# A change to a kernel

A Trainium2 kernel in raw Bass. Each change is traced through the code before it is run; then its result is given, and at the end why.

## The inputs

The reference program's inputs, by name, type and shape:

~~~text
x: float32 [16, 128, 256]
ctx_2048: float32 [16, 128, 256]
L0_xattn_Wh: float32 [2, 128, 128]
L0_xattn_wg_w: float32 [256, 256]
L0_xattn_wo_w: float32 [256, 256]
L0_xattn_gn_gamma: float32 [256]
L0_xattn_gn_beta: float32 [256]
L0_ffn_gate_w: float32 [8, 256]
L0_ffn_w_gate: float32 [8, 256, 176]
L0_ffn_w_up: float32 [8, 256, 176]
L0_ffn_w_down: float32 [8, 176, 256]
L0_ffn_shgate_w: float32 [256]
L0_ffn_shw_gate: float32 [256, 352]
L0_ffn_shw_up: float32 [256, 352]
L0_ffn_shw_down: float32 [352, 256]
L1_xattn_theta_w: float32 [64, 128]
L1_xattn_theta_b: float32 [64]
L1_xattn_phi_w: float32 [64, 128]
L1_xattn_phi_b: float32 [64]
L1_xattn_g_w: float32 [64, 128]
L1_xattn_g_b: float32 [64]
L1_xattn_ln_gamma: float32 [64, 256]
L1_xattn_ln_beta: float32 [64, 256]
L1_xattn_out_w: float32 [128, 64]
L1_xattn_out_b: float32 [128]
L1_ffn_w_gate: float32 [1024, 256]
L1_ffn_w_up: float32 [1024, 256]
L1_ffn_w_down: float32 [256, 1024]
~~~

## The kernel

This version passes the check below. Parts that the changes do not touch are left out, as marked.

~~~python
from contextlib import ExitStack
import concourse.bass as bass
from concourse import mybir
ALU = mybir.AluOpType
ACT = mybir.ActivationFunctionType
AX = mybir.AxisListType
F32 = mybir.dt.float32
F32R = mybir.dt.float32r
BF16 = mybir.dt.bfloat16
P = 128
NB = 16
D = 256
DC = D // P
HEADS, HD = 2, 128
NE, HE, HS = 8, 176, 352
HID = NE * HE + HS
NCH = -(-HID // P)
CH = [min(P, HID - P * j) for j in range(NCH)]
NROUTE = NE + 1
GT = 4
NG = NB // GT
GN = GT * P
# ... lines 23 to 52 left out
    def sb(self, name, shape, dt=F32, stack=None):
        return (stack or self.stack).enter_context(self.nc.sbuf_tensor(name, shape, dt))
# ... lines 55 to 64 left out
    def __init__(self, core, name, rows=P):
# ... lines 66 to 76 left out
def norm_stats(dve, n, src, t, u, base=0):
    dve.bn_stats(n.stats[:, u], src).then_inc(n.stats_done[u], 1)
def stats_landed(dve, n, t, u, base=0):
    if not isinstance(t, int):
        dve.wait_ge(n.stats_done[u], t + base + 1)
def norm_aggr(dve, n, t, u, eps, base=0):
    if isinstance(t, int):
        dve.wait_ge(n.stats_done[u], t + base + 1)
    dve.bn_aggr(n.mv[:, u], n.stats[:, u]).then_inc(n.mv_done[u], 1)
    dve.wait_ge(n.mv_done[u], t + base + 1)
    dve.wait_ge(n.rstd_done[u], t + base)
    dve.tensor_scalar(n.ve[:, u:u + 1], n.mv[:, u, 1:2], eps, None, ALU.add).then_inc(n.ve_done[u], 1)
def norm_rstd(pool, n, half, t, u, base=0):
    pool.wait_ge(n.ve_done[u], t + base + 1)
    pool.tensor_tensor(n.rstd[:, u:u + 1], n.ve[:, u:u + 1], half[:, u:u + 1], ALU.pow).then_inc(n.rstd_done[u], 1)
def normalise(dve, n, out, src, t, u, base=0):
    dve.wait_ge(n.rstd_done[u], t + base + 1)
    dve.tensor_scalar(out, src, n.mv[:, u, 0:1], n.rstd[:, u:u + 1], ALU.subtract, ALU.mult).then_inc(n.h_done[u], 1)
def program(nc, a, out, upto="all"):
    with ExitStack() as stack:
        whole = Core(nc, stack)
        bank = [stack.enter_context(nc.psum_tensor(f"bank{i}", [P, 512], F32)) for i in range(8)]
        x = whole.sb("x", [P, NB, D])
        ident = whole.sb("ident", [P, P])
        identb = whole.sb("identb", [P, P], BF16)
        half = whole.sb("half", [P, 2])
        kept = whole.sb("kept", [P, NB, D])
        late_w = whole.sb("late_w", [P, 3, IC * D])
        wabs_part = whole.sb("wabs_part", [P, NG, 3])
        late_in = whole.sem("late_in")
        late = (kept, late_w, wabs_part, late_in)
        with ExitStack() as part:
            first_layers(nc, a, Core(nc, part), bank, x, ident, identb, half, late)
        if upto == "B":
            with nc.Block() as block:
                @block.sync
                def _(sp):
                    done = nc.alloc_semaphore(name="done")
                    sp.dma_start(out["x2"], x[:]).then_inc(done, 16)
                    sp.wait_ge(done, 16)
            return
        with ExitStack() as part:
            last_layers(nc, a, out, Core(nc, part), bank, x, ident, half, late)
def first_layers(nc, a, core, bank, x, ident, identb, half, late):
    sb, sem, sem2 = core.sb, core.sem, core.sem2
    h = sb("h", [P, 2, D])
    ln, gn = Norm(core, "ln"), Norm(core, "gn")
    s1 = ExitStack()
    v, late_w, wabs_part, late_in = late
    w = late_w[:, 0:2].rearrange("p i (b d) -> p (i b) d", b=NB // 2)
    w_raw = late_w[:, 2, 0:2 * WSTEP].rearrange("p (u n) -> p u n", u=2)
    ctxT = late_w[:, 2, 2 * WSTEP:2 * WSTEP + 2 * D].rearrange("p (u h s) -> p u h s", u=2, h=HEADS)
    s2 = ExitStack()
    w_hi = sb("w_hi", [P, WPACK], F32R, s2)
    w_lo = sb("w_lo", [P, WPACK], F32R, s2)
    h2_hi = sb("h2_hi", [P, NB, DC, P], F32R, s2)
# ... lines 133 to 139 stand in the diff
    wh = sb("wh", [P, HEADS, HD], F32, s3)
    whT = sb("whT", [P, HEADS, HD], F32, s3)
    whwh = sb("whwh", [P, HEADS, HD], F32, s3)
    wg = sb("wg", [P, DC, D], F32, s3)
    wo = sb("wo", [P, DC, D], F32, s3)
    decayT = sb("decayT", [P, HEADS, P], F32, s3)
    attT = sb("attT", [P, HEADS, P], F32, s3)
    gamma = sb("gamma", [P, D], F32, s3)
    beta = sb("beta", [P, D], F32, s3)
    nmr = sb("nmr", [P, 2], F32, s3)
    router = sb("router", [P, DC, P], F32, s3)
    router_hi = sb("router_hi", [P, DC, P], F32R, s3)
    router_lo = sb("router_lo", [P, DC, P], F32R, s3)
    y = sb("y", [P, 2, D], F32, s3)
    prod = sb("prod", [P, 2, D], F32, s3)
    prodT = sb("prodT", [P, 2, DC, P], F32, s3)
    s3.close()
    s5 = ExitStack()
    silu_g = sb("silu_g", [P, 2, GN], F32, s5)
    act_f = sb("act_f", [P, 2, GN], F32, s5)
    act_hi = sb("act_hi", [P, 2, GN], F32R, s5)
    act_lo = sb("act_lo", [P, 2, GN], F32R, s5)
    gate3 = sb("gate3", [P, NB, 3 * NROUTE], BF16, s5)
    s5.close()
    lgT = v[0:NROUTE, :, 0:P]
    lg = v[:, :, P:P + NROUTE]
# ... lines 166 to 172 stand in the diff
    middle = w[:, :, P + 48:P + 49]
    s2.close()
    s1.close()
    consts_in = sem("consts_in")
    cast_in = sem("cast_in")
    x_in = sem2("x_in")
    ctxT_in = sem2("ctxT_in")
    wraw_in = sem2("wraw_in")
    exponents = sem("exponents")
    wh_ready = sem("wh_ready")
    whwh_done = sem("whwh_done")
    hT_done = sem2("hT_done")
    hT_copied = sem2("hT_copied")
    v_done = sem2("v_done")
    v_copied = sem2("v_copied")
    r_done = sem2("r_done")
    r_copied = sem2("r_copied")
    w_done = sem2("w_done")
    w_copied = sem2("w_copied")
    scored = sem2("scored")
    whi_done = sem2("whi_done")
    wlo_done = sem2("wlo_done")
    att_masked = sem("att_masked")
    att_done = sem("att_done")
    router_split = sem("router_split")
    o_done = sem2("o_done")
    nmr_done = sem2("nmr_done")
    y_done = sem2("y_done")
    yg_done = sem2("yg_done")
    yb_done = sem2("yb_done")
    prod_done = sem2("prod_done")
    prodT_done = sem2("prodT_done")
    prodT_copied = sem2("prodT_copied")
    delta_done = sem2("delta_done")
    x1_done = sem2("x1_done")
    h2T_done = sem2("h2T_done")
    h2hi_done = sem2("h2hi_done")
    h2lo_done = sem2("h2lo_done")
    logitsT_done = sem("logitsT_done")
    logitsT_copied = sem("logitsT_copied")
    logits_done = sem("logits_done")
    routing = sem("routing")
    tanh_done = sem("tanh_done")
    gate3_done = sem("gate3_done")
    gatesT_done = sem("gatesT_done")
    gatesT_copied = sem("gatesT_copied")
    g_done = sem2("g_done")
    u_done = sem2("u_done")
    spread_done = sem2("spread_done")
    silu_done = sem2("silu_done")
    su_done = sem2("su_done")
    act_done = sem2("act_done")
    acthi_done = sem2("acthi_done")
    actlo_done = sem2("actlo_done")
    down_done = sem2("down_done")
    x2_done = sem("x2_done")
    psT, psV, psR, psW = [bank[0], bank[1]], bank[2], bank[3], bank[4]
    psS = [bank[5], bank[6]]
    psO, psPT, psD, psHT = [bank[0], bank[1]], bank[2], bank[3], [bank[4], bank[7]]
    psG, psU, psC, psY = bank[0:2], bank[2:4], bank[4:6], bank[6:8]
    def tokens(ap, g, c):
# ... lines 234 to 245 stand in the diff
            sp.dma_start(entry(x[:], t, u), a["x"].rearrange("(t u) p d -> t u p d", u=2)[bass.ds(t, 1), u].rearrange("o p d -> p (o d)")).then_inc(x_in[u], 16)
        def load_ctxT(t, u):
            sp.wait_ge(ctxT_in[u], 16 * t)
            sp.wait_ge(scored[u], t)
            sp.dma_start(ctxT[:, u], a["ctxT"].rearrange("p (t u) h s -> p t u h s", u=2)[:, bass.ds(t, 1), u].rearrange("p o h s -> p (o h) s")).then_inc(ctxT_in[u], 16)
        steps(sp, NB, [(0, load_x), (2, load_ctxT)])
        for u in range(2):
            sp.wait_ge(wlo_done[u], NB // 2)
        sp.wait_ge(gatesT_copied, 2)
        sp.dma_start(v[:], a["ctx"].rearrange("b p d -> p b d")).then_inc(late_in, 16)
        for i, src in enumerate(("qgate", "qup", "qdown")):
# ... lines 257 to 263 stand in the diff
            dve.wait_ge(x_in[u], 16 * (t + 1))
            dve.wait_ge(ln.h_done[u], t)
            norm_stats(dve, ln, entry(x[:], t, u), t, u)
        def s_aggr(t, u):
            norm_aggr(dve, ln, t, u, LN_EPS)
        def s_h(t, u):
            stats_landed(dve, ln, t + u, 1 - u)
            dve.wait_ge(hT_done[u], t)
            normalise(dve, ln, h[:, u], entry(x[:], t, u), t, u)
        def s_w(t, u):
            dve.wait_ge(w_done[u], t + 1)
            dve.tensor_scalar(entry(w[:], t, u), psW[:, 0:D], 0.0, None, ALU.max).then_inc(w_copied[u], 1)
        steps(dve, NB, [(3, s_w), (0, s_stats), (1, s_h), (0, s_aggr)])
        for u in range(2):
            dve.wait_ge(scored[u], NB // 2)
        for k in range(HEADS):
            dve.tensor_tensor(attT[:, k], psS[k][:, 0:P], decayT[:, k], ALU.mult).then_inc(att_masked, 1)
        dve.wait_ge(att_masked, HEADS)
        dve.scalar_tensor_tensor(out=attT[:], in0=attT[:], scalar=-1.0, in1=attT[:], op0=ALU.mult, op1=ALU.max).then_inc(att_masked, 1)
        dve.wait_ge(att_masked, HEADS + 1)
        dve.tensor_scalar(attT[:], attT[:], 1.0, None, ALU.max).then_inc(att_done, 1)
        def s_h2(t, u):
            dve.wait_ge(h2T_done[u], t)
            if not isinstance(t, int):
                dve.wait_ge(x1_done[u], t + 2)
            normalise(dve, ln, h[:, u], entry(x[:], t, u), t, u, NB // 2)
        def s_prod(t, u):
            stats_landed(dve, ln, t - 1, u, NB // 2)
            dve.wait_ge(yb_done[u], t + 1)
            dve.wait_ge(prodT_done[u], t)
            dve.tensor_tensor(prod[:, u], y[:, u], entry(w[:], t, u), ALU.mult).then_inc(prod_done[u], 1)
        def s_x1(t, u):
            dve.wait_ge(delta_done[u], t + 1)
            dve.tensor_tensor(entry(x[:], t, u), psD[:, 0:D], entry(x[:], t, u), ALU.add).then_inc(x1_done[u], 1)
        def s_stats2(t, u):
            if isinstance(t, int):
                dve.wait_ge(x1_done[u], t + 1)
            norm_stats(dve, ln, entry(x[:], t, u), t, u, NB // 2)
        def s_lo(t, u):
            dve.wait_ge(h2hi_done[u], t + 1)
            dve.tensor_tensor(entry(h2_lo[:], t, u), two(psHT[u]), entry(h2_hi[:], t, u).bitcast(F32),
                              ALU.subtract).then_inc(h2lo_done[u], 1)
        def s_aggr2(t, u):
            norm_aggr(dve, ln, t, u, LN_EPS, NB // 2)
        def s_gstats(t, u):
            dve.wait_ge(o_done[u], t + 1)
            norm_stats(dve, gn, psO[u][:, 0:D], t, u)
        def s_nmr(t, u):
            stats_landed(dve, gn, t + u, 1 - u)
            dve.wait_ge(gn.rstd_done[u], t + 1)
            dve.wait_ge(y_done[u], t)
            dve.scalar_tensor_tensor(out=nmr[:, u:u + 1], in0=gn.mv[:, u, 0:1], scalar=-1.0, in1=gn.rstd[:, u:u + 1],
                                     op0=ALU.mult, op1=ALU.mult).then_inc(nmr_done[u], 1)
        def s_gaggr(t, u):
            norm_aggr(dve, gn, t, u, GN_EPS)
        steps(dve, NB, [(0, s_gstats), (1, s_nmr), (0, s_gaggr), (4, s_x1), (6, s_h2), (4, s_stats2), (2, s_prod), (4, s_aggr2), (7, s_lo)])
        step = [0]
        def then(op):
# ... lines 322 to 337 stand in the diff
        then(dve.tensor_reduce(middle, mine, AX.X, ALU.add))
        then(dve.tensor_tensor(gate[:, :, 0:NE], lg[:, :, 0:NE], middle.to_broadcast([P, NB, NE]), ALU.subtract))
        then(dve.tensor_scalar(gate[:, :, NE:NROUTE], lg[:, :, NE:NROUTE], 0.5, None, ALU.mult))
        dve.wait_ge(tanh_done, 1)
        then(dve.scalar_tensor_tensor(out=gate, in0=gate, scalar=1.0, in1=chosen, op0=ALU.add, op1=ALU.mult))
        for q in range(3):
            part = gate3[:, :, q * NROUTE:(q + 1) * NROUTE]
            then(dve.tensor_copy(part, gate if q == 0 else rest))
            if q < 2:
                then(dve.tensor_tensor(rest, gate if q == 0 else rest, part, ALU.subtract))
# ... lines 348 to 354 stand in the diff
        dve.sem_inc(x2_done, 1)
        def weigh(g, j):
            u, n, m = j % 2, 7 * g + j // 2, CH[j]
            dve.wait_ge(silu_done[u], n + 2)
            dve.wait_ge(u_done[u], n + 1)
            dve.wait_ge(acthi_done[u], n + 1)
            dve.wait_ge(actlo_done[u], n + 1)
            dve.tensor_tensor(act_f[0:m, u], silu_g[0:m, u], psU[u][0:m, :], ALU.mult).then_inc(su_done[u], 1)
            dve.wait_ge(su_done[u], n + 2)
            dve.wait_ge(spread_done[u], n + 1)
            dve.tensor_tensor(act_f[0:m, u], act_f[0:m, u], psC[u][0:m, :], ALU.mult).then_inc(act_done[u], 1)
        def add_down(g):
            dve.wait_ge(down_done[0], 7 * g + 8)
            dve.wait_ge(down_done[1], 7 * g + 8)
            for k in range(2):
                xs = x[:].rearrange("p (g i) d -> p g i d", g=NG)[:, bass.ds(g, 1), 2 * k:2 * k + 2].rearrange("p o i d -> p (o i d)")
                dve.tensor_tensor(xs, psY[k][:, :], xs, ALU.add).then_inc(x2_done, 1)
        def group(g):
            for j in range(2, NCH):
                weigh(g, j)
            dve.wait_ge(late_in, 4 * 16)
            dve.tensor_reduce(wabs_part[:, bass.ds(g, 1)].rearrange("p o i -> p (o i)"),
                              late_w[:].rearrange("p i (g n) -> p g i n", g=NG)[:, bass.ds(g, 1)].rearrange("p o i n -> p (o i) n"),
                              AX.X, ALU.add, apply_absolute_value=True)
        weigh(0, 0)
        weigh(0, 1)
        with dve.Fori(0, NG - 1) as g:
            group(g)
            weigh(g + 1, 0)
            weigh(g + 1, 1)
            add_down(g)
        group(NG - 1)
        add_down(NG - 1)
    @block.gpsimd
    def _(pool):
        pool.dma_start(identb[:], a["ident"]).then_inc(cast_in, 16)
        pool.dma_start(spread[:], a["spread"]).then_inc(cast_in, 16)
        pool.memset(half[:], -0.5).then_inc(exponents, 1)
        pool.wait_ge(exponents, 1)
        def s_rstd(t, u):
            norm_rstd(pool, ln, half, t, u)
        def s_wlo(t, u):
            pool.wait_ge(whi_done[u], t + 1)
            pool.tensor_tensor(entry(w_lo[:].rearrange("p (b n) -> p b n", b=NB), t, u), w_raw[:, u],
                               entry(w_hi[:].rearrange("p (b n) -> p b n", b=NB), t, u).bitcast(F32), ALU.subtract).then_inc(wlo_done[u], 1)
        steps(pool, NB, [(0, s_rstd), (1, s_wlo)])
        pool.wait_ge(router_split, 1)
        pool.tensor_tensor(router_lo[:], router[:], router_hi[:].bitcast(F32), ALU.subtract).then_inc(router_split, 1)
        def s_rstd2(t, u):
            norm_rstd(pool, ln, half, t, u, NB // 2)
        def s_yg(t, u):
            pool.wait_ge(y_done[u], t + 1)
            pool.tensor_tensor(y[:, u], y[:, u], gamma[:], ALU.mult).then_inc(yg_done[u], 1)
        def s_yb(t, u):
            pool.wait_ge(yg_done[u], t + 1)
            pool.tensor_tensor(y[:, u], y[:, u], beta[:], ALU.add).then_inc(yb_done[u], 1)
        def s_grstd(t, u):
            pool.wait_ge(y_done[u], t)
            norm_rstd(pool, gn, half, t, u)
        steps(pool, NB, [(0, s_grstd), (1, s_yg), (5, s_rstd2), (1, s_yb)])
        for u in range(2):
            pool.sem_inc(actlo_done[u], 1)
        def low(g, j):
            u, n, m = j % 2, 7 * g + j // 2, CH[j]
            pool.wait_ge(acthi_done[u], n + 2)
            pool.tensor_tensor(act_lo[0:m, u], act_f[0:m, u], act_hi[0:m, u].bitcast(F32), ALU.subtract).then_inc(actlo_done[u], 1)
        with pool.Fori(0, NG) as g:
            for j in range(NCH):
                low(g, j)
    @block.scalar
    def _(act):
        def s_hT(t, u):
            act.wait_ge(hT_done[u], t + 1)
            act.wait_ge(w_done[u], t)
            act.activation(hT[:, u], two(psT[u]), ACT.Copy).then_inc(hT_copied[u], 1)
        def s_v(t, u):
            act.wait_ge(v_done[u], t + 1)
            act.activation(entry(v[:], t, u), psV[:, 0:D], ACT.Copy).then_inc(v_copied[u], 1)
        def s_r(t, u):
            act.wait_ge(r_done[u], t + 1)
            act.wait_ge(scored[u], t)
            act.activation(r[:, u], two(psR), ACT.Copy).then_inc(r_copied[u], 1)
        def load_wraw(t, u):
            act.wait_ge(wraw_in[u], 16 * t)
            act.wait_ge(wlo_done[u], t)
            act.dma_start(w_raw[:, u], a["wpack"].rearrange("p (t u n) -> p t u n", u=2, n=WSTEP)[:, bass.ds(t, 1), u].rearrange("p o n -> p (o n)")).then_inc(wraw_in[u], 16)
        def s_whi(t, u):
            act.wait_ge(wraw_in[u], 16 * (t + 1))
            act.activation(entry(w_hi[:].rearrange("p (b n) -> p b n", b=NB), t, u), w_raw[:, u], ACT.Copy).then_inc(whi_done[u], 1)
        steps(act, NB, [(0, load_wraw), (1, s_whi), (1, s_v), (1, s_r), (0, s_hT)])
        act.activation(router_hi[:], router[:], ACT.Copy).then_inc(router_split, 1)
        def s_h2hi(t, u):
            act.wait_ge(h2T_done[u], t + 1)
            act.activation(entry(h2_hi[:], t, u), two(psHT[u]), ACT.Copy).then_inc(h2hi_done[u], 1)
        def s_prodT(t, u):
            act.wait_ge(prodT_done[u], t + 1)
            act.wait_ge(delta_done[u], t)
            act.activation(prodT[:, u], two(psPT), ACT.Copy).then_inc(prodT_copied[u], 1)
        def s_y(t, u):
            act.wait_ge(nmr_done[u], t + 1)
            act.wait_ge(prod_done[u], t)
            act.activation(y[:, u], psO[u][:, 0:D], ACT.Identity, bias=nmr[:, u:u + 1],
                           scale=gn.rstd[:, u:u + 1]).then_inc(y_done[u], 1)
# ... lines 458 to 464 stand in the diff
            act.sem_inc(silu_done[u], 1)
            act.sem_inc(acthi_done[u], 1)
        def silu(g, j):
            u, n, m = j % 2, 7 * g + j // 2, CH[j]
            act.wait_ge(g_done[u], n + 1)
            act.wait_ge(su_done[u], n + 1)
            act.activation(silu_g[0:m, u], psG[u][0:m, :], ACT.Silu).then_inc(silu_done[u], 1)
        def high(g, j):
            u, n, m = j % 2, 7 * g + j // 2, CH[j]
            act.wait_ge(act_done[u], n + 2)
            act.wait_ge(down_done[u], n + 1)
            act.activation(act_hi[0:m, u], act_f[0:m, u], ACT.Copy).then_inc(acthi_done[u], 1)
        with act.Fori(0, NG) as g:
            for j in range(NCH):
                silu(g, j)
# ... lines 480 to 486 stand in the diff
        pe.wait_ge(wh_ready, 1)
        def s_T(t, u):
            pe.wait_ge(ln.h_done[u], t + 1)
            pe.wait_ge(hT_copied[u], t)
            for c in range(DC):
                mm = pe.transpose(psT[u][:, c * P:(c + 1) * P], h[:, u, c * P:(c + 1) * P], ident[:])
            mm.then_inc(hT_done[u], 1)
        def s_v(t, u):
            pe.wait_ge(ctxT_in[u], 16 * (t + 1))
            pe.wait_ge(v_copied[1 - u], t + u)
            for k in range(HEADS):
                mm = pe.matmul(psV[:, k * P:(k + 1) * P], ctxT[:, u, k], wh[:, k], start=True, stop=True)
            mm.then_inc(v_done[u], 1)
        def s_r(t, u):
            pe.wait_ge(hT_copied[u], t + 1)
            pe.wait_ge(r_copied[1 - u], t + u)
            for k in range(HEADS):
                mm = pe.matmul(psR[:, k * P:(k + 1) * P], whwh[:, k], hT[:, u, k], start=True, stop=True)
            mm.then_inc(r_done[u], 1)
        def s_w(t, u):
            pe.wait_ge(w_copied[1 - u], t + u)
            for c in range(DC):
                mm = pe.matmul(psW[:, 0:D], hT[:, u, c], wg[:, c], start=(c == 0), stop=(c == DC - 1))
            mm.then_inc(w_done[u], 1)
        def s_score(t, u):
            pe.wait_ge(r_copied[u], t + 1)
            first = isinstance(t, int) and t == 0 and u == 0
            last = isinstance(t, int) and t == NB // 2 - 1 and u == 1
            for k in range(HEADS):
                mm = pe.matmul(psS[k][:, 0:P], ctxT[:, u, k], r[:, u, k], start=first, stop=last, skip_group_check=True)
            mm.then_inc(scored[u], 1)
        steps(pe, NB, [(0, s_T), (1, s_score), (0, s_v), (0, s_r), (0, s_w)], peel=4)
        def s_h2T(t, u):
            pe.wait_ge(ln.h_done[u], t + NB // 2 + 1)
            pe.wait_ge(h2lo_done[u], t)
            for c in range(DC):
                mm = pe.transpose(psHT[u][:, c * P:(c + 1) * P], h[:, u, c * P:(c + 1) * P], ident[:])
            mm.then_inc(h2T_done[u], 1)
        def s_wo(t, u):
            pe.wait_ge(prodT_copied[u], t + 1)
            pe.wait_ge(x1_done[1 - u], t + u)
            for c in range(DC):
                mm = pe.matmul(psD[:, 0:D], prodT[:, u, c], wo[:, c], start=(c == 0), stop=(c == DC - 1))
            mm.then_inc(delta_done[u], 1)
        def s_pT(t, u):
            pe.wait_ge(prod_done[u], t + 1)
            pe.wait_ge(prodT_copied[1 - u], t + u)
            for c in range(DC):
                mm = pe.transpose(psPT[:, c * P:(c + 1) * P], prod[:, u, c * P:(c + 1) * P], ident[:])
            mm.then_inc(prodT_done[u], 1)
        def s_o(t, u):
            pe.wait_ge(y_done[u], t)
            for k in range(HEADS):
                mm = pe.matmul(psO[u][:, k * HD:(k + 1) * HD], attT[:, k], entry(v[:], t, u)[:, k * HD:(k + 1) * HD],
                               start=True, stop=True)
            mm.then_inc(o_done[u], 1)
        for u in range(2):
            pe.wait_ge(v_copied[u], NB // 2)
            pe.wait_ge(w_copied[u], NB // 2)
# ... lines 546 to 572 stand in the diff
            u, n, m = j % 2, 7 * g + j // 2, CH[j]
            pe.wait_ge(act_done[u], n + 1)
            for ps, base, free, done in ((psG, 0, silu_done, g_done), (psU, DC * HID, su_done, u_done)):
                pe.wait_ge(free[u], n + 1)
                i = 0
                for c in range(DC):
                    cols = base + c * HID + j * P
                    for wt, xt in ((w_hi, h2_hi), (w_hi, h2_lo), (w_lo, h2_hi)):
# ... lines 581 to 586 stand in the diff
            u, n, m = j % 2, 7 * g + j // 2, CH[j]
            pe.wait_ge(actlo_done[u], n + 2)
            if j == 0:
                pe.wait_ge(x2_done, 2 * g + 1)
            cols = 2 * DC * HID + j * D
            for i in range(GT):
                for q, (at, wt) in enumerate(((act_hi, w_hi), (act_hi, w_lo), (act_lo, w_hi))):
                    mm = pe.matmul(psY[i // 2][:, (i % 2) * D:(i % 2 + 1) * D], at[0:m, u, i * P:(i + 1) * P], wt[0:m, cols:cols + D],
                                   start=(j == 0 and q == 0 and i % 2 == 0), stop=(j == NCH - 1 and q == 2 and i % 2 == 1),
                                   skip_group_check=True)
# ... lines 597 to 611 stand in the diff
def last_layers(nc, a, out, core, bank, x, ident, half, late):
    sb, sem, sem2 = core.sb, core.sem, core.sem2
    ctxn, late_w, wabs_part, late_in = late
    h = sb("h_late", [P, 2, D])
    ln = Norm(core, "ln_late")
    lnq = Norm(core, "ln_quant")
    thetaw = sb("thetaw", [P, P])
    gphiw = sb("gphiw", [P, P])
    outw = sb("outw", [P, P])
    projb = sb("projb", [P, 2])
    gb = sb("gb", [LAT, 1])
    outb = sb("outb", [P, 1])
    lngamma, lnbeta = (sb(n, [LAT, D]) for n in ("lngamma", "lnbeta"))
    mean64 = sb("mean64", [LAT, P])
    gphi = sb("gphi", [P, 2, D])
    theta = sb("theta", [P, 2, D])
    gx = sb("gx", [P, 2, 2, LAT])
    negmax = sb("negmax", [P, 2, 2])
    prob = sb("prob", [P, 2, 2, D])
    probsum = sb("probsum", [P, 2, 2])
    probinv = sb("probinv", [P, 2, 2])
    probT = sb("probT", [P, 2, 2, D])
    tx = sb("tx", [LAT, 2, D])
    tstats = sb("tstats", [LAT, 2, 6])
    tmv = sb("tmv", [LAT, 2, 2])
    tall = sb("tall", [LAT, 2, 2])
    tneg = sb("tneg", [LAT, 2])
    tve = sb("tve", [LAT, 2])
    trstd = sb("trstd", [LAT, 2])
    ty = sb("ty", [LAT, 2, D])
    th = sb("th", [P, 2, D])
    xc = sb("xc", [P, 2, D])
    wabs = sb("wabs", [P, 4])
    ones = sb("ones", [P, P])
    wscale = sb("wscale", [P, 4])
    thr = sb("thr", [P, 2, 3])
    wneg = sb("wneg", [P, 2, 3, P])
    wq = sb("wq", [P, 3, IC * D], BF16)
    hmax = sb("hmax", [P, 2, 3])
    yscale = sb("yscale", [P, 2, 3])
    qf = sb("qf", [P, 2, D])
    xqT = sb("xqT", [P, 2, DC, P], BF16)
    silu2 = sb("silu2", [P, 2, INNER])
    gu = sb("gu", [P, 2, INNER])
    gus = sb("gus", [P, 2, 4])
    oscale = sb("oscale", [P, 2])
    hqT = sb("hqT", [P, 2, IC, P], BF16)
    x4 = sb("x4", [P, 2, D])
    roundc = sb("roundc", [P, 2])
    small_in = sem("small_in")
    late_set = sem("late_set")
    wabs_done = sem("wabs_done")
    wtotal_done = sem("wtotal_done")
    wscale_done = sem("wscale_done")
# ... lines 666 to 707 left out
    psProj, psScore, psProbT, psTx, psOut, psGx, psMean = bank[0], bank[1:3], bank[3], bank[4], bank[5], bank[6], bank[7]
    psXq, psGate, psUp, psHq, psDown = bank[0], bank[1:3], bank[3:5], bank[5:7], bank[7]
# ... lines 710 to 713 left out
    def _(sp):
        for dst, src in ((gphiw, "gphiw"), (thetaw, "thetaw"), (projb, "projb"), (gb, "gb"), (outb, "outb"), (lngamma, "lngamma"),
                         (lnbeta, "lnbeta"), (outw, "outw")):
            sp.dma_start(dst[:], a[src]).then_inc(small_in, 16)
# ... lines 718 to 724 left out
    def _(dve):
        dve.tensor_reduce(wabs[:, 0:3], wabs_part[:].rearrange("p g i -> p i g"), AX.X, ALU.add).then_inc(wabs_done, 1)
# ... lines 727 to 729 left out
        dve.tensor_scalar(wscale[:, 0:2], psMean[:, 0:2], 1.0 / (INNER * D), Q_EPS, ALU.mult, ALU.add).then_inc(wscale_done, 1)
        dve.tensor_scalar(wscale[:, 3:4], psMean[:, 2:3], 1.0 / (INNER * D), Q_EPS, ALU.mult, ALU.add).then_inc(wscale_done, 1)
        dve.wait_ge(wscale_done, 2)
        for k, half_scale in enumerate((0.5, -0.5)):
            dve.tensor_scalar(thr[:, k, 0:2], wscale[:, 0:2], half_scale, None, ALU.mult).then_inc(wscale_done, 1)
            dve.tensor_scalar(thr[:, k, 2:3], wscale[:, 3:4], half_scale, None, ALU.mult).then_inc(wscale_done, 1)
        dve.tensor_scalar(wscale[:, 2:3], wscale[:, 1:2], 1.0 / 127.0, None, ALU.mult).then_inc(wscale_done, 1)
# ... lines 737 to 756 left out
        def c_var(t, u):
# ... lines 758 to 762 left out
            dve.scalar_tensor_tensor(out=tneg[:, u:u + 1], in0=tall[:, u, 0:1], scalar=tall[:, u, 0:1], in1=tall[:, u, 1:2],
                                     op0=ALU.mult, op1=ALU.subtract).then_inc(tstep[u], 1)
            dve.wait_ge(tstep[u], 4 * t + 4)
            dve.tensor_scalar(tve[:, u:u + 1], tneg[:, u:u + 1], -1.0, LN_EPS, ALU.mult, ALU.add).then_inc(tve_done[u], 1)
        def c_taggr(t, u):
# ... lines 768 to 771 left out
            dve.scalar_tensor_tensor(out=tmv[:, u, 1:2], in0=tmv[:, u, 0:1], scalar=tmv[:, u, 0:1], in1=tmv[:, u, 1:2],
                                     op0=ALU.mult, op1=ALU.add).then_inc(tstep[u], 1)
        def c_y1(t, u):
            dve.wait_ge(th_done[u], t)
            dve.wait_ge(tstep[u], 4 * t + 3)
            dve.scalar_tensor_tensor(out=ty[:, u], in0=tx[:, u], scalar=tall[:, u, 0:1], in1=lngamma[:],
                                     op0=ALU.subtract, op1=ALU.mult).then_inc(ty_done[u], 1)
        def c_y2(t, u):
            dve.wait_ge(ty_done[u], 2 * t + 1)
            dve.wait_ge(trstd_done[u], t + 1)
            dve.scalar_tensor_tensor(out=ty[:, u], in0=ty[:, u], scalar=trstd[:, u:u + 1], in1=lnbeta[:],
                                     op0=ALU.mult, op1=ALU.add).then_inc(ty_done[u], 1)
        def c_x3(t, u):
            dve.wait_ge(out_done[u], t + 1)
            dve.wait_ge(xc_done[u], t + 1)
            dve.scalar_tensor_tensor(out=entry(x[:], t, u), in0=psOut[:, 0:D], scalar=outb[:, 0:1], in1=xc[:, u],
                                     op0=ALU.add, op1=ALU.add).then_inc(x3_done[u], 1)
# ... lines 789 to 793 left out
        def c_wq(t, u):
            dve.wait_ge(wneg_done[u], t + 1)
            for i in range(3):
                op = dve.scalar_tensor_tensor(out=entry(wq[:, i].rearrange("p (b n) -> p b n", b=NB), t, u),
                                              in0=entry(late_w[:, i].rearrange("p (b n) -> p b n", b=NB), t, u), scalar=thr[:, 0, i:i + 1],
                                              in1=wneg[:, u, i], op0=ALU.is_gt, op1=ALU.subtract)
# ... lines 800 to 814 left out
        def d_hscale(t, u):
            dve.wait_ge(hmax_done[u], 3 * t + 1)
            dve.tensor_scalar(hmax[:, u, 1:2], hmax[:, u, 0:1], 1.0 / 127.0, Q_EPS, ALU.mult, ALU.add).then_inc(hmax_done[u], 1)
# ... lines 818 to 820 left out
            dve.tensor_scalar(yscale[:, u], wscale[:, 0:3], hmax[:, u, 1:2], None, ALU.mult).then_inc(qscale_done[u], 1)
        def d_gu(k):
            def stage(t, u):
# ... lines 824 to 826 left out
                dve.tensor_tensor(gu[:, u, k * 512:(k + 1) * 512], psUp[k][:, :], silu2[:, u, k * 512:(k + 1) * 512],
                                  ALU.mult).then_inc(gu_done[u], 1)
# ... lines 829 to 832 left out
        def d_guscale(t, u):
            dve.wait_ge(gumax_done[u], t + 1)
            dve.wait_ge(qscale_done[u], t + 1)
            dve.tensor_scalar(gus[:, u, 1:2], gus[:, u, 0:1], yscale[:, u, 2:3], Q_EPS, ALU.mult, ALU.add).then_inc(guscale_done[u], 1)
            dve.wait_ge(guscale_done[u], 4 * t + 1)
            dve.reciprocal(gus[:, u, 2:3], gus[:, u, 1:2]).then_inc(guscale_done[u], 1)
            dve.tensor_scalar(oscale[:, u:u + 1], gus[:, u, 1:2], wscale[:, 3:4], None, ALU.mult).then_inc(guscale_done[u], 1)
            dve.wait_ge(guscale_done[u], 4 * t + 3)
            dve.tensor_scalar(gus[:, u, 3:4], gus[:, u, 2:3], yscale[:, u, 1:2], None, ALU.mult).then_inc(guscale_done[u], 1)
        def d_x4(t, u):
            dve.wait_ge(down2_done[u], t + 1)
            dve.wait_ge(stored[u], 16 * t)
            dve.scalar_tensor_tensor(out=x4[:, u], in0=psDown[:, 0:D], scalar=oscale[:, u:u + 1], in1=entry(x[:], t, u),
                                     op0=ALU.mult, op1=ALU.add).then_inc(x4_done[u], 1)
# ... lines 847 to 849 left out
    def _(pool):
        pool.memset(ones[:], 1.0).then_inc(late_set, 1)
# ... lines 852 to 855 left out
        def c_prob(t, u):
            pool.wait_ge(inv_done[u], t + 1)
            pool.tensor_tensor(prob[:, u], prob[:, u], probinv[:, u].unsqueeze(2).to_broadcast([P, 2, D]), ALU.mult).then_inc(prob_done[u], 1)
        def c_xc(t, u):
            pool.wait_ge(x3_done[u], t)
            pool.tensor_tensor(xc[:, u], entry(x[:], t, u), entry(ctxn[:], t, u), ALU.add).then_inc(xc_done[u], 1)
# ... lines 862 to 869 left out
    def _(act):
# ... lines 871 to 879 left out
        def c_gx(t, u):
            act.wait_ge(gx_psum[u], t + 1)
            act.wait_ge(pv_done[u], t)
            act.activation(gx[:, u], two(psGx)[:, :, 0:LAT], ACT.Copy).then_inc(gx_copied[u], 1)
# ... lines 884 to 891 left out
        def c_probT(t, u):
            act.wait_ge(probT_done[u], t + 1)
            act.wait_ge(pv_done[u], t)
            act.activation(probT[:, u], two(psProbT, 512), ACT.Copy).then_inc(probT_copied[u], 1)
# ... lines 896 to 932 left out
    def _(pe):
        pe.wait_ge(late_set, 5)
        pe.wait_ge(wabs_done, 1)
        pe.matmul(psMean[:, 0:3], ones[:], wabs[:, 0:3], start=True, stop=True).then_inc(wtotal_done, 1)
# ... lines 937 to 943 left out
        def c_gx(t, u):
            pe.wait_ge(proj_copied[u], 2 * t + 1)
            pe.wait_ge(gx_copied[1 - u], t + u)
            for k in range(2):
                mm = pe.transpose(psGx[:, k * P:(k + 1) * P], gphi[:, u, k * P:(k + 1) * P], ident[:])
# ... lines 949 to 955 left out
        def c_probT(t, u):
            pe.wait_ge(prob_done[u], t + 1)
            pe.wait_ge(probT_copied[1 - u], t + u)
            for sh in range(2):
                for th_ in range(2):
                    mm = pe.transpose(psProbT[:, sh * D + th_ * P:sh * D + (th_ + 1) * P], prob[:, u, th_, sh * P:(sh + 1) * P], ident[:])
# ... lines 962 to 981 left out
        def d_xqT(t, u):
            pe.wait_ge(qf_done[u], t + 1)
            pe.wait_ge(xqT_copied[1 - u], t + u)
            for c in range(DC):
                mm = pe.transpose(psXq[:, c * P:(c + 1) * P], qf[:, u, c * P:(c + 1) * P], ident[:])
# ... lines 987 to 1000 left out
        def d_hqT(k):
            def stage(t, u):
                pe.wait_ge(guround_done[u], t + 1)
                pe.wait_ge(hqT_copied[1 - u], 2 * (t + u))
                for c in range(4):
                    n = (4 * k + c) * P
                    mm = pe.transpose(psHq[k][:, c * P:(c + 1) * P], silu2[:, u, n:n + P], ident[:])
# ... lines 1008 to 1013 left out
                mm = pe.matmul(psDown[:, 0:D], hqT[:, u, c], wq[:, 2, c * D:(c + 1) * D], start=(c == 0), stop=(c == IC - 1))
            mm.then_inc(down2_done[u], 1)
        steps(pe, NB, [(1, d_up), (3, d_down), (2, d_hqT(1)), (0, d_xqT), (2, d_hqT(0)), (0, d_gate)])
def kernel(x, ctx_2048, L0_xattn_Wh, L0_xattn_wg_w, L0_xattn_wo_w, L0_xattn_gn_gamma, L0_xattn_gn_beta,
           L0_ffn_gate_w, L0_ffn_w_gate, L0_ffn_w_up, L0_ffn_w_down, L0_ffn_shgate_w, L0_ffn_shw_gate,
           L0_ffn_shw_up, L0_ffn_shw_down, L1_xattn_theta_w, L1_xattn_theta_b, L1_xattn_phi_w,
           L1_xattn_phi_b, L1_xattn_g_w, L1_xattn_g_b, L1_xattn_ln_gamma, L1_xattn_ln_beta,
           L1_xattn_out_w, L1_xattn_out_b, L1_ffn_w_gate, L1_ffn_w_up, L1_ffn_w_down):
    import numpy as np
    import concourse.bacc as bacc
    from concourse.bass_utils import run_bass_kernel_spmd
    arr = np.asarray
    c = np.ascontiguousarray
    def rows(m):
        return c(m.reshape(-1, P, m.shape[1]).transpose(1, 0, 2))
    def side(experts, shared):
        return np.concatenate([arr(experts).transpose(1, 0, 2).reshape(D, -1), arr(shared)], 1)
    down = np.concatenate([arr(L0_ffn_w_down).reshape(-1, D), arr(L0_ffn_shw_down), np.zeros((NCH * P - HID, D), np.float32)], 0)
    gates = np.concatenate([arr(L0_ffn_gate_w), arr(L0_ffn_shgate_w)[None], np.zeros((P - NROUTE, D), np.float32)], 0)
    wh = arr(L0_xattn_Wh)
    none = np.zeros((P, P - LAT), np.float32)
    arrays = {
        "x": c(arr(x)), "ctx": c(arr(ctx_2048)),
        "ctxT": c(arr(ctx_2048).reshape(NB, P, HEADS, HD).transpose(3, 0, 2, 1)),
        "wh": c(wh.transpose(1, 0, 2)), "whT": c(wh.transpose(2, 0, 1)),
        "wg": rows(arr(L0_xattn_wg_w)), "wo": rows(arr(L0_xattn_wo_w)),
        "gamma": c(np.broadcast_to(arr(L0_xattn_gn_gamma), (P, D))),
        "beta": c(np.broadcast_to(arr(L0_xattn_gn_beta), (P, D))),
        "wpack": c(np.concatenate([rows(m).reshape(P, -1) for m in
                                   (side(L0_ffn_w_gate, L0_ffn_shw_gate), side(L0_ffn_w_up, L0_ffn_shw_up), down)], 1)),
        "router": rows(c(gates.T)),
        "thetaw": c(np.concatenate([none, arr(L1_xattn_theta_w).T], 1)),
        "gphiw": c(np.concatenate([arr(L1_xattn_g_w).T, arr(L1_xattn_phi_w).T], 1)),
        "outw": c(np.concatenate([arr(L1_xattn_out_w).T, none.T], 0)),
        "projb": c(np.stack([np.concatenate([none[0], arr(b)]) for b in (L1_xattn_theta_b, L1_xattn_phi_b)], 1)),
        "gb": c(arr(L1_xattn_g_b)[:, None]), "outb": c(arr(L1_xattn_out_b)[:, None]),
        "lngamma": c(arr(L1_xattn_ln_gamma)), "lnbeta": c(arr(L1_xattn_ln_beta)),
        "qgate": rows(arr(L1_ffn_w_gate).T), "qup": rows(arr(L1_ffn_w_up).T), "qdown": rows(arr(L1_ffn_w_down).T),
        **constants(),
    }
    nc = bacc.Bacc("TRN2", target_bir_lowering=False, num_devices=1)
    aps = {k: nc.dram_tensor(f"in_{k}", m.shape, mybir.dt.from_np(m.dtype), kind="ExternalInput").ap() for k, m in arrays.items()}
    out = nc.dram_tensor("out", (NB, P, D), F32, kind="ExternalOutput").ap()
    program(nc, aps, out)
    r = run_bass_kernel_spmd(nc, [{f"in_{k}": m for k, m in arrays.items()}], core_ids=[0])
    return r.results[0]["out"]
def constants():
    import numpy as np
    gamma = 1.0 - 2.0 ** (-5.0 - np.arange(HEADS))
    late = np.arange(P)[None, :] - np.arange(P)[:, None]
    mask = np.where(late[None] <= 0, gamma[:, None, None] ** late[None].astype(np.float64), 0.0)
    mask = mask / np.sqrt(mask.sum(-1))[:, None, :]
    spread = np.zeros((3, NROUTE, NCH * P), np.float32)
# ... lines 1067 to 1076 stand in the diff
~~~

## The check

Each version is built for the chip and then run in the instruction-level simulator with its race detector on. The run must end, and the outputs must be finite and agree with the reference within bounds. A version can fail by a data race, a semaphore race, a deadlock, NaN or inf, wrong values, a read of memory that it has not written, or a refusal by the build. The simulator fills memory that was never written with NaN and refuses most reads of bytes that still belong to an earlier tile. The race detector takes semaphore waits and drains, with what follows from them, as order. Queue order serves between TensorE's matmuls and transposes, except in the row-tile case below; on another engine it does not order a compute instruction's write after an earlier compute instruction's read, whatever the distance. It also counts as data races, when nothing orders them, two engines on one PSUM bank and 32-partition quadrant, reads included; two matmuls from different row tiles of one tiling mode into one bank and quadrant; and two Pool instructions in which different Q7 cores both read or both write the same 16 partitions, the cores being counted from each operand's start partition. A wait on an engine's compute instruction covers its earlier compute instructions. Most reads of SBUF or PSUM bytes last written under another tensor's name are refused, padding included.

## Change 1, to the kernel above

~~~diff
--- before.py
+++ after.py
@@ -133,7 +133,6 @@
     h2_lo = sb("h2_lo", [P, NB, DC, P], F32R, s2)
     gates = sb("gates", [3 * NROUTE, NB, P], BF16, s2)
     spread = sb("spread", [3 * NROUTE, NCH * P], BF16, s2)
-    before = sb("before", [P, NE, NE], F32, s2)
     s3 = ExitStack()
     hT = sb("hT", [P, 2, DC, P], F32, s3)
     r = sb("r", [P, 2, HEADS, P], F32, s3)
@@ -166,7 +165,6 @@
     gate = v[:, :, P + 16:P + 16 + NROUTE]
     rest = v[:, :, P + 32:P + 32 + NROUTE]
     above = w[:, :, 0:NE * NE].rearrange("p b (e f) -> p b e f", e=NE)
-    equal = w[:, :, NE * NE:2 * NE * NE].rearrange("p b (e f) -> p b e f", e=NE)
     rank = w[:, :, P:P + NE]
     chosen = w[:, :, P + 16:P + 16 + NROUTE]
     mine = w[:, :, P + 32:P + 32 + NE]
@@ -234,12 +232,12 @@
         return ap[:].rearrange("p (g b) c s -> p g b c s", g=NG)[:, bass.ds(g, 1), :, c].rearrange("p o b s -> p (o b) s")
     core.stack.callback(core.end)
     block = core.stack.enter_context(nc.Block())
-    ROUTED = 12
+    ROUTED = 9
     @block.sync
     def _(sp):
         for dst, src in ((ident, "ident"), (whT, "whT"), (wh, "wh")):
             sp.dma_start(dst[:], a[src]).then_inc(consts_in, 16)
-        for dst, src in ((wg, "wg"), (decayT, "decayT"), (wo, "wo"), (gamma, "gamma"), (beta, "beta"), (router, "router"), (before, "before")):
+        for dst, src in ((wg, "wg"), (decayT, "decayT"), (wo, "wo"), (gamma, "gamma"), (beta, "beta"), (router, "router")):
             sp.dma_start(dst[:], a[src]).then_inc(consts_in, 16)
         def load_x(t, u):
             sp.wait_ge(x_in[u], 16 * t)
@@ -257,7 +255,7 @@
             sp.dma_start(late_w[:, i], a[src].rearrange("p c n -> p (c n)")).then_inc(late_in, 16)
     @block.vector
     def _(dve):
-        dve.wait_ge(consts_in, 10 * 16)
+        dve.wait_ge(consts_in, 9 * 16)
         dve.wait_ge(whwh_done, 1)
         dve.tensor_copy(whwh[:], two(bank[0])).then_inc(wh_ready, 1)
         def s_stats(t, u):
@@ -322,16 +320,17 @@
             step[0] += 1
             op.then_inc(routing, 1)
             dve.wait_ge(routing, step[0])
+        dve.memset(chosen, 0.5)
+        then(dve.memset(above, 0.0))
         dve.wait_ge(logits_done, 1)
-        then(dve.tensor_copy(lg, bank[0][:, 0:16 * NB].rearrange("p (b e) -> p b e", b=NB)[:, :, 0:NROUTE]))
-        other = lg[:, :, 0:NE].unsqueeze(2).to_broadcast([P, NB, NE, NE])
-        own = lg[:, :, 0:NE].unsqueeze(3).to_broadcast([P, NB, NE, NE])
-        dve.memset(chosen, 0.5).then_inc(routing, 1)
-        dve.tensor_tensor(above, other, own, ALU.is_gt).then_inc(routing, 1)
-        step[0] += 2
-        then(dve.tensor_tensor(equal, other, own, ALU.is_equal))
-        then(dve.tensor_tensor(equal, equal, before[:].unsqueeze(1).to_broadcast([P, NB, NE, NE]), ALU.mult))
-        then(dve.tensor_tensor(above, above, equal, ALU.add))
+        then(dve.tensor_copy(lg, bank[6][:, 0:16 * NB].rearrange("p (b e) -> p b e", b=NB)[:, :, 0:NROUTE]))
+        for e in range(NE):
+            own = lg[:, :, e:e + 1]
+            if e:
+                op = dve.tensor_tensor(above[:, :, e, 0:e], lg[:, :, 0:e], own.to_broadcast([P, NB, e]), ALU.is_ge)
+            if e < NE - 1:
+                op = dve.tensor_tensor(above[:, :, e, e + 1:NE], lg[:, :, e + 1:NE], own.to_broadcast([P, NB, NE - 1 - e]), ALU.is_gt)
+        then(op)
         then(dve.tensor_reduce(rank, above, AX.X, ALU.add))
         then(dve.tensor_scalar(chosen[:, :, 0:NE], rank, 2.0, 0.5, ALU.is_lt, ALU.mult))
         then(dve.tensor_tensor(mine, chosen[:, :, 0:NE], lg[:, :, 0:NE], ALU.mult))
@@ -348,7 +347,7 @@
         dve.sem_inc(gate3_done, 1)
         dve.wait_ge(gatesT_done, 1)
         for k in range(2):
-            dve.tensor_copy(gates[:, 8 * k:8 * (k + 1)], bank[2 + k][0:3 * NROUTE, :].bitcast(BF16).rearrange("q (b s) -> q b s", b=8)).then_inc(gatesT_copied, 1)
+            dve.tensor_copy(gates[:, 8 * k:8 * (k + 1)], bank[7 - k][0:3 * NROUTE, :].bitcast(BF16).rearrange("q (b s) -> q b s", b=8)).then_inc(gatesT_copied, 1)
         for u in range(2):
             dve.sem_inc(su_done[u], 1)
             dve.sem_inc(act_done[u], 1)
@@ -458,7 +457,7 @@
         steps(act, NB, [(7, s_h2hi), (0, s_y), (2, s_prodT)])
         for g in range(NG):
             act.wait_ge(logitsT_done, g + 1)
-            act.activation(lgT[:, GT * g:GT * (g + 1)], bank[5 + g % 2][0:NROUTE, :].rearrange("q (b s) -> q b s", b=GT), ACT.Copy).then_inc(logitsT_copied, 1)
+            act.activation(lgT[:, GT * g:GT * (g + 1)], bank[4 + g % 2][0:NROUTE, :].rearrange("q (b s) -> q b s", b=GT), ACT.Copy).then_inc(logitsT_copied, 1)
         act.wait_ge(routing, ROUTED)
         act.activation(gate, gate, ACT.Tanh).then_inc(tanh_done, 1)
         for u in range(2):
@@ -480,7 +479,7 @@
                 high(g, j)
     @block.tensor
     def _(pe):
-        pe.wait_ge(consts_in, 10 * 16)
+        pe.wait_ge(consts_in, 9 * 16)
         for k in range(HEADS):
             mm = pe.matmul(bank[0][:, k * P:(k + 1) * P], whT[:, k], whT[:, k], start=True, stop=True)
         mm.then_inc(whwh_done, 1)
@@ -546,27 +545,21 @@
         pe.wait_ge(att_done, 1)
         steps(pe, NB, [(4, s_pT), (0, s_o), (4, s_wo), (7, s_h2T)])
         pe.wait_ge(router_split, 2)
-        for u in range(2):
-            pe.wait_ge(h2lo_done[u], NB // 2)
         for g in range(NG):
+            for u in range(2):
+                pe.wait_ge(h2lo_done[u], GT // 2 * (g + 1))
             if g >= 2:
                 pe.wait_ge(logitsT_copied, g - 1)
             n = 0
             for c in range(DC):
                 for wt, xt in ((router_hi, h2_hi), (router_hi, h2_lo), (router_lo, h2_hi)):
-                    mm = pe.matmul(bank[5 + g % 2][:, :], wt[:, c], xt[:, GT * g:GT * (g + 1), c], start=(n == 0), stop=(n == 5))
+                    mm = pe.matmul(bank[4 + g % 2][:, :], wt[:, c], xt[:, GT * g:GT * (g + 1), c], start=(n == 0), stop=(n == 5))
                     n += 1
             mm.then_inc(logitsT_done, 1)
         pe.wait_ge(logitsT_copied, NG)
         for b in range(NB):
-            mm = pe.transpose(bank[0][:, 16 * b:16 * b + NROUTE], lgT[:, b], ident[0:NROUTE, 0:NROUTE])
+            mm = pe.transpose(bank[6][:, 16 * b:16 * b + NROUTE], lgT[:, b], ident[0:NROUTE, 0:NROUTE])
         mm.then_inc(logits_done, 1)
-        pe.wait_ge(gate3_done, 1)
-        pe.wait_ge(cast_in, 32)
-        for b in range(NB):
-            mm = pe.transpose(bank[2 + b // 8][0:3 * NROUTE, :].bitcast(BF16)[:, (b % 8) * P:(b % 8 + 1) * P], gate3[:, b], identb[:])
-        mm.then_inc(gatesT_done, 1)
-        pe.wait_ge(gatesT_copied, 2)
         for u in range(2):
             pe.sem_inc(down_done[u], 1)
         def up(g, j):
@@ -581,6 +574,8 @@
                         mm = pe.matmul(ps[u][0:m, :], wt[:, cols:cols + m], tokens(xt, g, c), start=(i == 0), stop=(i == 5))
                         i += 1
                 mm.then_inc(done[u], 1)
+        def spread_gates(g, j):
+            u, m = j % 2, CH[j]
             pe.matmul(psC[u][0:m, :], spread[:, j * P:j * P + m], gates[:].rearrange("q (g b) s -> q g (b s)", g=NG)[:, bass.ds(g, 1)].rearrange("q o n -> q (o n)"),
                       start=True, stop=True).then_inc(spread_done[u], 1)
         def down(g, j):
@@ -597,15 +592,26 @@
             mm.then_inc(down_done[u], 1)
         up(0, 0)
         up(0, 1)
+        pe.wait_ge(gate3_done, 1)
+        pe.wait_ge(cast_in, 32)
+        for b in range(NB):
+            mm = pe.transpose(bank[7 - b // 8][0:3 * NROUTE, :].bitcast(BF16)[:, (b % 8) * P:(b % 8 + 1) * P], gate3[:, b], identb[:])
+        mm.then_inc(gatesT_done, 1)
+        pe.wait_ge(gatesT_copied, 2)
+        spread_gates(0, 0)
+        spread_gates(0, 1)
         with pe.Fori(0, NG - 1) as g:
             for j in range(2, NCH):
                 up(g, j)
+                spread_gates(g, j)
                 down(g, j - 2)
             for j in range(2):
                 up(g + 1, j)
+                spread_gates(g + 1, j)
                 down(g, NCH - 2 + j)
         for j in range(2, NCH):
             up(NG - 1, j)
+            spread_gates(NG - 1, j)
             down(NG - 1, j - 2)
         for j in range(2):
             down(NG - 1, NCH - 2 + j)
@@ -1067,10 +1073,8 @@
     for e in range(NE):
         spread[:, e, e * HE:(e + 1) * HE] = 1.0
     spread[:, NE, NE * HE:HID] = 1.0
-    before = np.broadcast_to(np.tril(np.ones((NE, NE), np.float32), -1), (P, NE, NE))
     return {
         "ident": np.eye(P, dtype=np.float32),
         "decayT": np.ascontiguousarray((mask / np.sqrt(HD)).transpose(2, 0, 1).astype(np.float32)),
         "spread": spread.reshape(3 * NROUTE, NCH * P),
-        "before": np.ascontiguousarray(before),
     }
~~~

### Trace

1. The diff, in order.
   - `before` and `equal` go. `ROUTED` goes from 12 to 9, and `consts_in` counts from 10 to 9 DMAs.
   - DVE routing: the memset of `chosen` moves ahead of `logits_done`, with a new memset of `above`. `lg` is read from bank 6. Comparisons run per expert.
   - The gates copy reads banks 7 and 6.
   - ACT's `lgT` copy reads `bank[4 + g % 2]`.
   - PE logits: the wait on `h2lo_done` becomes per group, the output moves to bank 4 or 5, and the transposes to bank 6.
   - The gates transposes move after `up(0, 0)` and `up(0, 1)`, into banks 7 and 6. `spread_gates` is split out of `up`.

2. `consts_in`. The DMAs are ident, whT, wh plus wg, decayT, wo, gamma, beta, router: 3 + 6 = 9. Both waits ask 9 * 16 = 144, the full sum. `before` has no reader left. This closes.

3. `ROUTED`. The `then` calls are: memset above 1, lg 2, last comparison 3, rank 4, chosen 5, mine 6, middle 7, gate subtract 8, gate times 0.5 is 9. ACT's Tanh waits for 9, after both parts of `gate` are written. The count agrees.

4. Comparison values. For e=0, only f=1..7 is written, with `is_gt`. For e=3, f=0..2 uses `is_ge` and f=4..7 `is_gt`. For e=7, only f=0..6 is written, with `is_ge`. The diagonal keeps the memset 0. The old `before` was 1 for f<e, so ties give the same rank. Writes are disjoint, and the wait on the last comparison covers the earlier ones. The `chosen` memset is covered by the wait on the memset after it.

5. Early memsets over `w`. Could `s_prod` still be reading `w`? DVE's queue does not order this write after the read. For t=7, `s_x1` waits `delta_done[u]` at 8. That follows `prodT_copied`, then `prodT_done`, then `prod_done` at 8, for each u. The reads have finished, so the memsets are ordered.

6. Bank 6. Its old user is `psS[1]`, read for `attT`; PE waits `att_done`. The 16 logit transposes fill columns 0 to 248, and DVE's copy waits `logits_done`. The gates transposes reuse bank 6 after `gate3_done`, which follows that copy. `down` follows `gatesT_copied` 2. The bank assignment holds here.

7. Banks 4 and 5 for logitsT. The line `psHT = [bank[4], bank[7]]` makes bank 4 the buffer for h2T with u=0. Is it free when group 0's matmuls start? Its readers are ACT `s_h2hi` (`two(psHT[u])`) and DVE `s_lo` (`dve.tensor_tensor(entry(h2_lo[:], t, u), two(psHT[u]), ...)`).
   - PE's last stages: `s_h2T(7, 0)` waits `h2lo_done[0]` at 7 and writes bank 4. `s_h2T(7, 1)` waits `h2lo_done[1]` at 7 and `ln.h_done[1]` at 16, and writes bank 7.
   - PE then waits `router_split` at 2, reached before the second phase. For g=0 it waits `h2lo_done[u]` at `GT // 2 * 1` = 2 for each u. There is no `logitsT_copied` wait, since g<2.
   - The first matmul then writes `bank[4][:, :]`, 512 columns on 128 partitions.
   - `s_lo(7, 0)` makes `h2lo_done[0]` 8. No PE wait before that matmul asks for 8; the highest asked is 7.

8. Can another wait imply it? `ln.h_done[1]` at 16 comes from `s_h2(7, 1)`, lag 6 on DVE. `s_lo(7, 0)` has lag 7 and belongs to the previous half-step, so both fall in one step, and the list puts `s_h2` before `s_lo`. The increment of 16 therefore precedes the read and does not cover it. `h2lo_done[1]` at 7 is `s_lo(6, 1)`, also earlier. The body of `steps` is left out, but with lag 6 against 7 and this list order nothing puts `s_lo(7, 0)` earlier. ACT's `s_h2hi(7, 0)` read of bank 4 likewise has no PE wait behind it.
   The PE write and the DVE read therefore touch the same bytes of one bank in all four quadrants with nothing between them. The Trainium skill's PSUM page says two engines on one bank and quadrant at once raise `PSUM_COLLISION` and that colliding reads return wrong data. The removed waits for `NB // 2` = 8 supplied this edge. Groups 1, 2, 3 wait 4, 6, 8, too late for g=0.

9. h2 data for the groups. g=0 reads batches 0 to 3, which is t=0,1 for each u; 2 increments cover them, and `h2lo_done` implies `h2hi_done`. g=3 waits 8. The operand reads are sound.

10. `up` moved ahead of the gates. Are its waits met? For g=0, j=0, u=0, n=0 it executes `pe.wait_ge(act_done[u], n + 1)`, i.e. at least 1; `su_done[0]` must be at least 1 too. The increments of `act_done` are `dve.sem_inc(act_done[u], 1)` and those in `weigh`. Both stand on DVE after `dve.wait_ge(gatesT_done, 1)`. `gatesT_done` is now incremented by PE after `up(0, 1)`. PE waits for DVE and DVE for PE, so the run cannot end. Before the change the transposes stood ahead of `up`. This is a second fault, a certain hang.

11. `spread_gates(0, 0)` itself: psC is bank 4 or 5, and the lgT reads of those banks finished by `logitsT_copied` 4. It reads `gates` after `gatesT_copied` 2. In the loop it follows `up(g, j)`, whose `act_done` wait frees psC. Nothing new here.

12. Weighing. Two faults stand: the unordered use of bank 4 (steps 7 and 8) and the cycle over `act_done` and `gatesT_done` (step 10). The hang is certain on every schedule. The missing edge is also independent of timing for a detector that orders by waits: both accesses execute, and they execute before PE reaches `up(0, 0)`. The race should therefore be met first, with the deadlock as the close alternative if the detector does not report before the stop. The forecast is a data race on bank 4 between the group 0 logits matmul and the last reads of `psHT[0]`.

Verdict before the run: it fails with a data race (chance of passing: 2 in 100).

### Result

The version failed with a data race.

~~~text
PsumBankConflict: PSUM bank conflict (core 0): PE WRITE(bank4) and the earlier Activation READ(bank4) both use PSUM bank 4, partitions 0-31, and nothing orders them: the earlier instruction is Activation instruction #128 and engine PE is only synchronized with Activation instructions through #127.
Prior Instruction I-1513 : ACT Activation wait:S[h2T_done0]>=8 out=[dt.float32r@h2_hi_set+3584:[[4096, 128], [1, 256]]] in=[dt.float32@bank4_set:[[512, 128], [1, 256]], 0, 1, 0] func=ActivationFunctionType.Copy  update:S[h2hi_done0]++1
Current Instruction I-1995 :  PE Matmult wait:S[h2lo_done1]>=2 out=[dt.float32@bank4_set:[[512, 128], [1, 512]]] in=[dt.float32r@h2_hi_set:[[4096, 128], [256, 4], [1, 128]], dt.float32r@router_hi_set:[[256, 128], [1, 128]]] start_tensor_calc=True stop_tensor_calc=False tile_size=(128, 128) tile_position=(0, 0) 
~~~

## Trying a fix

Step 8 names this unordered read: PE's I-1995, `start_tensor_calc=True`, is group 0's first logits write into `bank4`; ACT's I-1513, waiting `h2T_done0` at 8, is `s_h2hi(7, 0)`. Step 10's cycle remains behind it. Banks 5 and 6 cure the race without delaying group 0.

~~~diff
--- before.py
+++ after.py
@@ -321,4 +321,7 @@
             op.then_inc(routing, 1)
             dve.wait_ge(routing, step[0])
+        for u in range(2):
+            dve.sem_inc(su_done[u], 1)
+            dve.sem_inc(act_done[u], 1)
         dve.memset(chosen, 0.5)
         then(dve.memset(above, 0.0))
@@ -349,7 +352,4 @@
         for k in range(2):
             dve.tensor_copy(gates[:, 8 * k:8 * (k + 1)], bank[7 - k][0:3 * NROUTE, :].bitcast(BF16).rearrange("q (b s) -> q b s", b=8)).then_inc(gatesT_copied, 1)
-        for u in range(2):
-            dve.sem_inc(su_done[u], 1)
-            dve.sem_inc(act_done[u], 1)
         dve.sem_inc(x2_done, 1)
         def weigh(g, j):
@@ -458,10 +458,10 @@
         for g in range(NG):
             act.wait_ge(logitsT_done, g + 1)
-            act.activation(lgT[:, GT * g:GT * (g + 1)], bank[4 + g % 2][0:NROUTE, :].rearrange("q (b s) -> q b s", b=GT), ACT.Copy).then_inc(logitsT_copied, 1)
-        act.wait_ge(routing, ROUTED)
-        act.activation(gate, gate, ACT.Tanh).then_inc(tanh_done, 1)
+            act.activation(lgT[:, GT * g:GT * (g + 1)], bank[5 + g % 2][0:NROUTE, :].rearrange("q (b s) -> q b s", b=GT), ACT.Copy).then_inc(logitsT_copied, 1)
         for u in range(2):
             act.sem_inc(silu_done[u], 1)
             act.sem_inc(acthi_done[u], 1)
+        act.wait_ge(routing, ROUTED)
+        act.activation(gate, gate, ACT.Tanh).then_inc(tanh_done, 1)
         def silu(g, j):
             u, n, m = j % 2, 7 * g + j // 2, CH[j]
@@ -554,5 +554,5 @@
             for c in range(DC):
                 for wt, xt in ((router_hi, h2_hi), (router_hi, h2_lo), (router_lo, h2_hi)):
-                    mm = pe.matmul(bank[4 + g % 2][:, :], wt[:, c], xt[:, GT * g:GT * (g + 1), c], start=(n == 0), stop=(n == 5))
+                    mm = pe.matmul(bank[5 + g % 2][:, :], wt[:, c], xt[:, GT * g:GT * (g + 1), c], start=(n == 0), stop=(n == 5))
                     n += 1
             mm.then_inc(logitsT_done, 1)
@@ -565,5 +565,4 @@
         def up(g, j):
             u, n, m = j % 2, 7 * g + j // 2, CH[j]
-            pe.wait_ge(act_done[u], n + 1)
             for ps, base, free, done in ((psG, 0, silu_done, g_done), (psU, DC * HID, su_done, u_done)):
                 pe.wait_ge(free[u], n + 1)
@@ -576,5 +575,6 @@
                 mm.then_inc(done[u], 1)
         def spread_gates(g, j):
-            u, m = j % 2, CH[j]
+            u, n, m = j % 2, 7 * g + j // 2, CH[j]
+            pe.wait_ge(act_done[u], n + 1)
             pe.matmul(psC[u][0:m, :], spread[:, j * P:j * P + m], gates[:].rearrange("q (g b) s -> q g (b s)", g=NG)[:, bass.ds(g, 1)].rearrange("q o n -> q (o n)"),
                       start=True, stop=True).then_inc(spread_done[u], 1)
~~~

`att_done` frees banks 5 and 6, and `logitsT_copied` orders their reuse. The initial `su_done`, `act_done` and `silu_done` counts now precede routing, so `up(0, 0)` cannot wait on the gates transposes. All `h2lo_done` and `logitsT_copied` waits already free banks 0 to 3. `act_done` guards only `psC`, hence its move into `spread_gates`. Totals are unchanged. The remaining risk is a semaphore race or an overlap in left-out lines, which looks small. Chance of passing: 87 in 100.

The patched version passed the check.

The run confirms that the race is gone and that the patched version ends; it was not run on a chip. The patch cures both faults and adds no extra order; it gives up bank 4 for the logits. It lifts step 10's cycle unrun, so moving PE's `act_done` wait is not proven alone. By the code, moving PE's wait alone would leave the cycle, since `up(0, 0)` also waits for the first count of `su_done`. "`act_done` guards only `psC`" holds for PE's wait: ACT's `high` also waits for it before reading `act_f`.

## Why change 1 failed

The check's rule decides: accesses of two engines to one bank and quadrant need an ordering edge. Before the change the logits did not use bank 4, and the full `h2lo_done` waits ordered its last `psHT[0]` reads before every later PE write. The Trainium skill's PSUM page says such overlap raises `PSUM_COLLISION` with wrong reads. A chip could also lose the transpose to `start=True` before it is read, so harm is real, though dependent on timing (not run).

For step 10: a wait's first count must not depend on work queued behind that wait.

The trace in hindsight. The forecast was right. Step 7 decided it, with step 8 excluding an implied order and naming the ACT read that the message reports; the DVE read that step 7 put first is equally unordered but not reported. The result settles that the race is reported before the hang of step 10. That hang was never run by itself: the same patch removed it together with the race, and the patched version ended. Step 8's order between `s_h2` and `s_lo` rested on the left-out body of `steps`; the message's #127 bears the conclusion out without it: `s_lo(7, 0)` waits for the count that ACT's #128 raises, so if PE were ordered after that DVE read it would be ordered after #128 too.

To carry over. When a full wait is split into per-group waits and the output also moves to another PSUM bank, check the bank's last readers separately from the operands: a count that covers group 0's inputs may not cover the final read of its output bank. When work moves ahead of a handshake, check that the first counts it waits for are not raised behind that handshake.
